# A change to a kernel

A Trainium2 kernel in raw Bass. Each change is traced through the code before it is run; then its result is given, and at the end why.

## The inputs

From the reference program:

~~~python
kernel_name = 'mk_lm_tower_d1_tok_ids768_r4_eb8435'
~~~

The reference program's inputs, by name, type and shape:

~~~text
x: int32 [4, 1024]
mask_BS_i2_0: int32 [4, 1024]
L0_tok_token_table: float32 [8000, 192]
L0_tok_segm_table: float32 [3, 192]
L0_attn_ln_w: float32 [192]
L0_attn_w_comp: float32 [192, 128]
L0_attn_w_qkv: float32 [128, 576]
L0_attn_w_reso: float32 [128, 48]
L0_attn_qn_w: float32 [16]
L0_attn_kn_w: float32 [16]
L0_attn_w_outgate: float32 [128, 192]
L0_attn_head_decay: float32 [12]
L0_attn_temperature: float32 [1]
L0_attn_w_proj: float32 [192, 192]
L0_attn_memn_w: float32 [192]
L0_attn_ffn_ln_w: float32 [192]
L0_attn_w1: float32 [192, 512]
L0_attn_w2: float32 [192, 512]
L0_attn_w3: float32 [512, 192]
L0_ffn_gate_w: float32 [192, 16]
L0_ffn_gate_b: float32 [16]
L0_ffn_fc1_w: float32 [16, 192, 384]
L0_ffn_fc1_b: float32 [16, 384]
L0_ffn_ln_w: float32 [16, 384]
L0_ffn_ln_b: float32 [16, 384]
L0_ffn_fc2_w: float32 [16, 384, 192]
L0_ffn_fc2_b: float32 [16, 192]
~~~

## The kernel

This version passes the check below. Parts that the changes do not touch are left out, as marked.

~~~python
from collections import namedtuple
from contextlib import ExitStack
import numpy as np
import concourse.bass as bass
from concourse import mybir
ALU = mybir.AluOpType
ACT = mybir.ActivationFunctionType
AX = mybir.AxisListType
F32 = mybir.dt.float32
F16 = mybir.dt.float16
I32 = mybir.dt.int32
U32 = mybir.dt.uint32
P = 128
NB, L, D = 4, 1024, 192
NT = NB * L // P
NG = L // P
G = NB
HD = D // 2
VOCAB, NSEG = 8000, 3
LAT, H, DH = 128, 12, 16
DV = DH + 1
HID = 512
E, FH = 16, 384
# ... lines 24 to 29 left out
CHUNKS = 4
META = CHUNKS * P
XW = META + 2 * TOPK + 2
HI1 = D - P
LO, HIS, ONES = P, P + D, P + D + 2 * (D - P)
PACKED = ((0, 0, P), (0, 1, P), (1, 0, P), (2, 2, P), (3, 3, HI1 + 2))
PI = float(np.pi)
PRIME = 4
WS = 64.0
HS = 16.0
def done(i, n=1, k=0):
    return i * n + k + 1 + PRIME
def prev(i, n=1):
    return i * n + PRIME
# ... lines 44 to 56 left out
        def tile(behind):
            m = k - behind
            if isinstance(q, int) and not 0 <= q * width + m < tiles:
                return None
            return q * width + m, m % width, q + m // width
# ... lines 62 to 84 left out
def program(nc, x, seg, tok_table, seg_table, ln_w, w_comp, w_qkv, w_reso, qn_w, kn_w, w_outgate,
# ... lines 86 to 89 left out
    with ExitStack() as top:
        def sbuf(ctx, name, shape, dt=F32):
            return ctx.enter_context(nc.sbuf_tensor(name, shape, dt))
# ... lines 93 to 101 left out
        def prime(eng, *ss):
            for s in ss:
                eng.sem_inc(s, PRIME)
        bank = [top.enter_context(nc.psum_tensor(f"bank{k}", [P, 512], F32)) for k in range(8)]
# ... lines 106 to 116 left out
        W1 = sbuf(top, "W1", [P, E, 4, FH], F16)
        W2 = sbuf(top, "W2", [P, E, 2, FK, D], F16)
        with ExitStack() as att:
            latT = sbuf(att, "latT", [P, 2, NT * P], F16)
            gates = sbuf(att, "gates", [P, NT, H])
            scale = sbuf(att, "scale", [P, NG, 2 * H])
# ... lines 123 to 125 left out
            with ExitStack() as emb:
                params = sbuf(emb, "params", [P, NT, 4 * H])
                wcomp = sbuf(emb, "wcomp", [HD, 2, LAT])
                wreso = sbuf(emb, "wreso", [P, 4 * H])
                pos = sbuf(emb, "pos", [P, NG, D])
                temp = sbuf(emb, "temp", [P, 1])
# ... lines 132 to 134 left out
                prepare(nc, sbuf, sems, prime, bank, locals())
            attend(nc, sbuf, sems, prime, bank, locals())
# ... lines 137 to 140 left out
        ffn(nc, sbuf, sems, prime, bank, locals())
        experts(nc, sbuf, sems, prime, bank, locals())
        release_sems()
def halves(w):
    return w.rearrange("(k d) n -> d k n", k=2)
def prepare(nc, sbuf, sems, prime, bank, v):
    v = named("Shared", v)
    NS = NB * NSEG
    PER = 2
    STEPS = NG + 3
    n1, n2 = 2 * FH, FK * D
    with ExitStack() as ctx:
# ... lines 153 to 170 left out
        cols = sbuf(ctx, "cols", [HD, 2, 2])
# ... lines 172 to 184 left out
        xT = sbuf(ctx, "xT", [HD, 2, G * P])
        latS = sbuf(ctx, "latS", [P, G * P])
        def lat_stage(part, first, parts, n):
            return v.latT[0:parts, part, first * G * P:first * G * P + 2 * n].bitcast(F32)
        wqkv = lat_stage(0, 2, P, 4 * D)
        wpr = lat_stage(1, 2, HD, 2 * D).rearrange("d (k n) -> d k n", k=2)
        def raw1(e, c):
            if e == E - 2:
                return lat_stage(c, 6, P, FH)
            if e == E - 1:
                return late[:, c * FH:(c + 1) * FH]
            return v.W1[:, e + PER, 2 * c:2 * c + 2].rearrange("d a n -> d (a n)").bitcast(F32)
        bias_at = slice(96, 96 + E)
        bias_raw = [v.W1[bias_at, k, 3].bitcast(F32) for k in range(2)]
        bias_half = [v.W1[bias_at, 2 + k, 3].rearrange("e (a n) -> e a n", a=2) for k in range(2)]
        def raw2(e):
            if e >= E - 2:
                k = e - (E - 2)
                a = late[:, n1 + k * n2:n1 + (k + 1) * n2]
# ... lines 204 to 209 stand in the diff
                 "ld_seg", "ld_b2", "ld_b1", "b1_hi", "b1_lo", "b1_put",
                 "ld_p0", "ld_p1", "ld_p2", "ld_p3", "ld_p4", "ld_p5", "ld_p6", "ld_e14", "ld_e15",
# ... lines 212 to 225 stand in the diff
        def pipeline(step):
            for n in range(STEPS):
                def tile(behind):
                    i = n - behind
                    return (i, i % 2, i // 2) if 0 <= i < NG else None
                step(tile, n)
        def pair(q):
            return range(PER * q, PER * q + PER) if 0 <= q < E // PER else ()
        def wait_raw(eng, e):
            if e < E - 2:
                eng.wait_ge(ld_pair[e // PER], PER * 4 * 16)
# ... lines 237 to 239 left out
        def _(sp):
            for k, a in enumerate((v.x, v.seg)):
                sp.dma_start(id_rows[:, k, :].bitcast(I32), a.rearrange("b (c p) -> (b c) p", p=P)).then_inc(s.ld_ids, 16)
            sp.dma_start(v.mats[:], v.c_mats).then_inc(s.ld_mats, 16)
            sp.dma_start(v.rows[:], v.c_rows.broadcast_to([P, 256])).then_inc(s.ld_mats, 16)
            sp.wait_ge(s.seg_clear, 1)
            for b in range(NB):
                sp.dma_start(v.segw[b * NSEG:(b + 1) * NSEG, b, :], v.seg_table).then_inc(s.ld_seg, 16)
# ... lines 248 to 254 stand in the diff
                    sp.dma_start(raw1(e, 1)[part * HI1:(part + 1) * HI1], v.fc1_w[e][P:D]).then_inc(sem, 16)
# ... lines 256 to 263 stand in the diff
                load(e, ld_pair[q])
                if e == 2 * PER:
                    sp.dma_start(v.B2[:], v.fc2_b).then_inc(s.ld_b2, 16)
# ... lines 267 to 269 left out
                    sp.dma_start(wpr, halves(v.w_proj)).then_inc(s.ld_wl, 16)
                    sp.dma_start(wqkv[:, 0:3 * D], v.w_qkv).then_inc(s.ld_wl, 16)
                    sp.dma_start(wqkv[:, 3 * D:], v.w_outgate).then_inc(s.ld_wl, 16)
            sp.wait_ge(s.early_ok, 1)
            sp.wait_ge(s.rope_ok, 4)
# ... lines 275 to 282 stand in the diff
        @block.gpsimd
        def _(pool):
            prime(pool, *own["pool"])
# ... lines 286 to 288 left out
            def gather(c, slot):
                for b in range(NB):
                    pool.indirect_dma_start(
                        tok[:, slot, b, :], None, v.tok_table,
                        bass.IndirectOffsetOnAxis(ap=v.tok_id[:, c, b:b + 1], axis=0)).then_inc(
                            (s.tok0, s.tok1)[slot], 16)
            def diagonals(q):
                for e in pair(q):
                    if e >= 2 * PER:
                        pool.wait_ge(s.raw2_read, e - 2 * PER + 1)
# ... lines 299 to 311 stand in the diff
                pool.wait_ge(s.xs_ok, prev(i, G))
                pool.tensor_scalar(va[:], var, 1e-5, None, ALU.add).then_inc(s.va_ok, 1)
                pool.wait_ge(s.va_ok, done(i))
                pool.tensor_tensor(rs[:], va[:], v.neghalf[:, 0:G], ALU.pow).then_inc(s.rs_ok, 1)
                pool.wait_ge(s.rs_ok, done(i))
                pool.tensor_tensor(r2[:], rs[:], rs[:], ALU.mult).then_inc(s.r2_ok, 1)
                pool.wait_ge(s.r2_ok, done(i))
                pool.tensor_tensor(m2[:], r2[:], var, ALU.mult).then_inc(s.m2_ok, 1)
                wait_alone(pool, s.m2_ok, done(i))
                pool.tensor_scalar(m2e[:], m2[:], 1e-6, None, ALU.add).then_inc(s.m2e_ok, 1)
                pool.wait_ge(s.m2e_ok, done(i))
                pool.tensor_tensor(p2[:], m2e[:], v.neghalf[:, 0:G], ALU.pow).then_inc(s.p2_ok, 1)
# ... lines 324 to 327 left out
            pool.wait_ge(s.cols_ok, 1)
# ... lines 329 to 331 left out
            for k in range(2):
                for c in range(2):
                    pool.tensor_tensor(v.rope[:, k, c], cs[:, k],
                                       qkn[:, c:c + 1, :].broadcast_to([P, NG, DH]),
                                       ALU.mult).then_inc(s.rope_ok, 1)
            for c in range(NG):
                norm(c)
                if c + 2 < NG:
# ... lines 340 to 346 stand in the diff
            prime(act, *own["act"])
            bc = lambda a, n: a.rearrange("(o n) -> o n", o=1).broadcast_to([P, n])
            for k, a in enumerate((v.ln_w, v.memn_w, v.ffn_ln_w)):
                act.dma_start(col_rows[2 * k:2 * k + 2, :], a.rearrange("(k d) -> k d", k=2)).then_inc(s.ld_cols, 16)
            for k, a in enumerate((v.eln_w, v.eln_b)):
                act.dma_start(ln_rows[:, k, :], a.rearrange("e (k p) -> (e k) p", p=P)).then_inc(s.ld_ln, 16)
            act.dma_start(v.lpos[:], v.c_lpos).then_inc(s.ld_small, 16)
            act.dma_start(dec[:, 0, :], bc(v.head_decay, H)).then_inc(s.ld_small, 16)
            act.dma_start(v.temp[:], bc(v.temperature, 1)).then_inc(s.ld_small, 16)
            for k, a in enumerate((v.qn_w, v.kn_w)):
                act.dma_start(qkn[:, k, :], bc(a, DH)).then_inc(s.ld_rope, 16)
            act.wait_ge(s.seg_turned, 1)
            for k in range(2):
                act.activation(hotT[:, k * 4 * P:(k + 1) * 4 * P], bank[6 + k][0:NS, :], ACT.Copy).then_inc(s.hot_ok, 1)
            def decays():
                act.wait_ge(s.ld_small, 3 * 16)
                act.activation(dec[:, 1, :], dec[:, 0, :], ACT.Tanh, scale=0.5).then_inc(s.tanh_ok, 1)
                act.wait_ge(s.decay_in, 1)
# ... lines 365 to 388 stand in the diff
            def second_scaled(q):
                for e in pair(q):
                    wait_raw(act, e)
                    act.wait_ge(s.raw2_read, e + 1)
                    act.wait_ge(s.cols_ok, 1)
                    w = raw2(e)
                    for k in range(FK):
                        ins = act.activation(w[:, k, :], w[:, k, :], ACT.Copy, scale=lnw[:, e, k:k + 1])
                    ins.then_inc(s.w2_scaled, 1)
            def second_hi(q):
                for e in pair(q):
                    act.wait_ge(s.centred, e + 1)
                    if e >= PER:
                        act.wait_ge(s.w2_lo, e - PER + 1)
                    act.activation(v.W2[:, e, 0], raw2(e), ACT.Copy, scale=WS).then_inc(s.w2_hi, 1)
            def step(tile, n):
                if tile(2):
# ... lines 406 to 412 stand in the diff
                        wait_alone(act, s.p2_ok, done(i))
                        act.wait_ge(s.xT_mm, prev(i))
# ... lines 415 to 423 stand in the diff
                    act.wait_ge(s.lat_kept, prev(i))
                    act.wait_ge(s.par_mm, prev(i))
                    act.activation(latS[:], bank[4][:], ACT.Silu).then_inc(s.lat_ok, 1)
                    wait_alone(act, s.lat_ok, done(i))
# ... lines 428 to 448 stand in the diff
            pe.wait_ge(s.ld_mats, 2 * 16)
            for k in range(2):
                pe.wait_ge(s.ids_clean, k + 1)
                pe.transpose(bank[4][:, k * NT:(k + 1) * NT], idf[:, k, :], v.ident[0:NT, 0:NT]).then_inc(s.id_turned, 1)
# ... lines 453 to 455 left out
            for k in range(2):
                pe.transpose(bank[3][:, k * m:(k + 1) * m], ln_rows[:, k, :], v.ident[0:m, 0:m])
            pe.transpose(bank[3][0:HD, 2 * m:2 * m + 6], col_rows, v.ident[0:6, 0:6]).then_inc(s.col_turned, 1)
            pe.wait_ge(s.seg_ok, 1)
            for c in range(NG):
                mm = pe.transpose(bank[6 + c // 4][0:NS, (c % 4) * P:(c % 4 + 1) * P],
# ... lines 462 to 465 left out
            def bias_sums(q):
                for e in pair(q):
                    pe.wait_ge(s.diag_ok, e + 1)
                    wait_raw(pe, e)
                    w = raw2(e)
                    for k in range(FK):
                        mm = pe.matmul(bank[7][0:E, 0:D], diag[:, e % (2 * PER), k, :], w[:, k, :],
                                       start=(e == 0 and k == 0), stop=(e == E - 1 and k == FK - 1))
                    mm.then_inc(s.raw2_read, 1)
            def column_sums(q):
                for e in pair(q):
                    pe.wait_ge(s.w2_scaled, e + 1)
                    if q:
                        pe.wait_ge(s.centred, PER * q)
                    w = raw2(e)
                    for k in range(FK):
                        mm = pe.matmul(bank[6][:, (e % PER) * D:(e % PER + 1) * D], v.ones, w[:, k, :],
                                       start=(k == 0), stop=(k == FK - 1))
                    mm.then_inc(s.col_sum, 1)
            def step(tile, n):
                if tile(0):
                    i = tile(0)[0]
                    pe.wait_ge(s.h_ok, prev(i, 2))
                    for k in range(2):
                        mm = pe.matmul(bank[k][:, 0:2 * D], hotT[:, i * P:(i + 1) * P],
                                       v.segw[:, 2 * k:2 * k + 2, :].rearrange("s b d -> s (b d)"),
                                       start=True, stop=True)
# ... lines 493 to 508 stand in the diff
                        pe.wait_ge(s.ld_reso, 16)
                    pe.wait_ge(s.lat_ok, done(i))
                    pe.wait_ge(s.par_ok, prev(i))
                    for b in range(G):
# ... lines 513 to 530 stand in the diff
            prime(dve, *own["dve"])
            m = [0]
            def link(ins):
                m[0] += 1
                ins.then_inc(s.chain, 1)
                dve.wait_ge(s.chain, m[0])
            dve.wait_ge(s.ld_ids, 2 * 16)
            for k, size in enumerate((VOCAB, NSEG)):
# ... lines 539 to 542 left out
                dve.sem_inc(s.ids_clean, 1)
            def by_group(k):
                return bank[4][:, k * NT:(k + 1) * NT].rearrange("p (b c) -> p c b", b=NB)
# ... lines 546 to 550 left out
            dve.sem_inc(s.seg_ok, 1)
            link(dve.tensor_copy(v.ident16[:], v.ident))
            dve.tensor_tensor(eye[:], v.rows[:, 0:E].rearrange("p (o e) -> p o e", o=1).broadcast_to([P, E, E]),
                              v.rows[:, 0:E].rearrange("p (e o) -> p e o", o=1).broadcast_to([P, E, E]),
                              ALU.is_equal).then_inc(s.eye_ok, 1)
            dve.wait_ge(s.col_turned, 1)
            w = 2 * E * FK
# ... lines 558 to 567 stand in the diff
                link(dve.tensor_scalar(dec[:, 2, :], dec[:, 2, :], 1e-5, 0.999, ALU.max, ALU.min))
                dve.tensor_scalar(dec[:, 4, :], dec[:, 2, :], -1.0, 1.0, ALU.mult, ALU.add).then_inc(s.decay_in, 1)
                dve.wait_ge(s.ln_ok, 1)
# ... lines 571 to 576 stand in the diff
                link(dve.tensor_scalar(v.scale[:, :, 0:H], dfe, 1e-5, None, ALU.mult))
                link(dve.tensor_scalar(dfe, df, 1e-8, None, ALU.add))
                link(dve.reciprocal(dfe, dfe))
                dt_b = dec[:, 4:5, :].broadcast_to([P, NG, H])
                link(dve.tensor_tensor(v.scale[:, :, H:], dfe, dt_b, ALU.mult))
                dve.sem_inc(s.early_ok, 1)
            def fold_attention():
                dve.wait_ge(s.ld_wl, 3 * 16)
                for k in range(2):
                    link(dve.tensor_scalar(wpr[:, k], wpr[:, k], cols[:, 1, k:k + 1], 0.5 * WS, ALU.mult, ALU.mult))
                for hi, lo, w, scale in ((v.wproj[:, 0], v.wproj[:, 1], wpr, 1.0),
                                         (v.wlat[:, 0], v.wlat[:, 1], wqkv, WS)):
                    link(dve.tensor_scalar(hi, w, scale, None, ALU.mult))
                    link(dve.scalar_tensor_tensor(lo, w, scale, hi, ALU.mult, ALU.subtract))
# ... lines 591 to 608 stand in the diff
                    dve.scalar_tensor_tensor(v.W2[:, e, 1], raw2(e), WS, v.W2[:, e, 0],
                                             ALU.mult, ALU.subtract).then_inc(s.w2_lo, 1)
            def step(tile, n):
                if tile(0):
                    i, slot, turn = tile(0)
                    t = tok[:, slot]
                    if i == 0:
                        dve.wait_ge(s.ld_pos, 16)
# ... lines 617 to 627 stand in the diff
                    for b in range(G):
                        dve.tensor_scalar(row(v.x1buf, i * G + b), row(v.hbuf, i * G + b), mv[:, b, 0:1], rs[:, b:b + 1],
                                          ALU.subtract, ALU.mult).then_inc(s.x_ok, 1)
                if tile(0):
                    i, slot, turn = tile(0)
                    t = tok[:, slot]
                    dve.wait_ge(s.pos_add, done(i))
                    dve.wait_ge(s.seg_mm, done(i))
                    for k in range(2):
                        dve.tensor_tensor(v.hbuf[:, i * G + 2 * k:i * G + 2 * k + 2, :], t[:, 2 * k:2 * k + 2, :],
                                          bank[k][:, 0:2 * D].rearrange("p (b d) -> p b d", b=2),
                                          ALU.add).then_inc(s.h_ok, 1)
                    wait_alone(dve, s.h_ok, done(i, 2, 1))
                    for b in range(G):
                        dve.bn_stats(stat[:, b, :], row(v.hbuf, i * G + b)).then_inc(s.stats, 1)
                    wait_alone(dve, s.m2_ok, prev(i))
                    wait_alone(dve, s.x_ok, prev(i, G))
# ... lines 645 to 656 stand in the diff
                    dve.tensor_copy(v.params[:, i * G:(i + 1) * G, :],
                                    bank[5][:, 0:G * 4 * H].rearrange("p (b n) -> p b n", b=G)).then_inc(s.par_ok, 1)
                if tile(2):
                    i = tile(2)[0]
                    dve.wait_ge(s.lat_hi, done(i))
                    if i == 2:
                        dve.wait_ge(s.wl_ok, 1)
# ... lines 664 to 702 stand in the diff
    v = named("Shared", v)
    NQ = 2 * H
    HB = H // 4
    hf = DH // 2
    with ExitStack() as ctx:
# ... lines 708 to 710 left out
        qn = sbuf(ctx, "qn", [P, 2, H, DH])
        t1 = sbuf(ctx, "t1", [P, 2, H, DH])
# ... lines 713 to 717 left out
        vaug = sbuf(ctx, "vaug", [P, NB, H, 2 * DH])
        og = sbuf(ctx, "og", [P, NB, D])
        qkT = sbuf(ctx, "qkT", [P, 2, HB * P])
        att = sbuf(ctx, "att", [P, 4, HB * P])
        state = sbuf(ctx, "state", [P, NB, HB * 4, 2 * DH])
# ... lines 723 to 750 left out
        def _(pool):
# ... lines 752 to 762 left out
            def step(tile):
# ... lines 764 to 775 left out
                if tile(0):
                    n, b, i = tile(0)
                    pool.wait_ge(s.a_zero, 6)
                    pool.wait_ge(s.a_o, done(n) - NB)
# ... lines 780 to 782 left out
                    pool.tensor_scalar(ms[:], ssum[:], 1.0 / DH, 1e-6 * WS * WS, ALU.mult, ALU.add).then_inc(s.a_ms, 1)
# ... lines 784 to 793 left out
        def _(act):
            prime(act, *own["act"])
            def step(tile):
                if tile(2):
# ... lines 798 to 800 left out
                    act.activation(qkT[:, 0, :], TQ[:, 0:HB * P], ACT.Copy).then_inc(s.a_qT, 1)
                    act.wait_ge(s.a_T, done(n))
                    act.activation(qkT[:, 1, :], TK[:, 0:HB * P], ACT.Copy).then_inc(s.a_kT, 1)
                if tile(3):
# ... lines 805 to 810 left out
                    act.activation(op[:, 0, :], on[:], ACT.Copy, scale=orn[:, 0:1]).then_inc(s.a_ohi, 1)
# ... lines 812 to 822 left out
                if tile(3):
# ... lines 824 to 826 left out
                    act.activation(oT[:].rearrange("p c n -> p (c n)"), half_bank(RB, 4 * P)[0:HD, :],
                                   ACT.Copy).then_inc(s.a_oTs, 1)
                if tile(0):
                    n, b, i = tile(0)
                    act.wait_ge(s.a_vaug, done(n))
                    act.wait_ge(s.a_upd, done(n) - NB)
                    act.activation(og[:, b], VO[:, D:2 * D], ACT.Tanh, scale=0.5 / WS).then_inc(s.a_tanh, 1)
                if tile(2):
# ... lines 835 to 837 left out
                    act.activation(outT[:], OB[:, 0:HB * P], ACT.Copy).then_inc(s.a_outs, 1)
            pipeline(act, step)
        @block.tensor
        def _(pe):
# ... lines 842 to 860 left out
            def step(tile):
                if tile(2):
# ... lines 863 to 883 left out
                    pe.wait_ge(s.a_state, done(n) - NB)
# ... lines 885 to 930 left out
        def _(dve):
# ... lines 932 to 944 left out
            def step(tile):
# ... lines 946 to 995 left out
                if tile(3):
                    n, b, i = tile(3)
                    dve.wait_ge(s.a_ohi, done(n))
                    dve.scalar_tensor_tensor(op[:, 1, :], on[:], orn[:, 0:1], op[:, 0, :],
                                             ALU.mult, ALU.subtract).then_inc(s.a_olo, 1)
# ... lines 1001 to 1009 left out
                if tile(0):
                    n, b, i = tile(0)
                    dve.wait_ge(s.a_vo, done(n))
                    dve.wait_ge(s.a_o, done(n) - NB)
                    dve.tensor_tensor(vaug[:, b, :, 0:DH], VO[:, 0:D].rearrange("p (h d) -> p h d", d=DH),
                                      v.gates[:, bass.ds(n, 1), :].rearrange("p o (h u) -> p (o h) u", u=1)
                                      .broadcast_to([P, H, DH]), ALU.mult).then_inc(s.a_vaug, 1)
# ... lines 1017 to 1035 left out
def ffn(nc, sbuf, sems, prime, bank, v):
    v = named("Shared", v)
    NH = HID // P
    with ExitStack() as ctx:
# ... lines 1040 to 1063 left out
        before = sbuf(ctx, "before", [P, G, E])
# ... lines 1065 to 1097 left out
        def _(sp):
            sp.dma_start(raw12[:, :, 0:HID], halves(v.w1)).then_inc(s.ld_w12, 16)
            sp.dma_start(raw12[:, :, HID:], halves(v.w2)).then_inc(s.ld_w12, 16)
            sp.dma_start(raw3[:], v.w3.rearrange("(k p) n -> p k n", p=P)).then_inc(s.ld_f, 16)
            sp.dma_start(rawg[:, 0], v.gate_w[0:P]).then_inc(s.ld_f, 16)
            for part in range(2):
                sp.dma_start(rawg[part * HI1:(part + 1) * HI1, 1], v.gate_w[P:D]).then_inc(s.ld_f, 16)
            sp.dma_start(gbias[:], v.gate_b.rearrange("(o n) -> o n", o=1)).then_inc(s.ld_f, 16)
            sp.wait_ge(s.f_gb, 2)
            for k in range(2):
                sp.dma_start(gw[HI1 + k:HI1 + k + 1, 3, :], gbias16[:, k]).then_inc(s.ld_gb, 16)
# ... lines 1109 to 1115 left out
            for store in f_store:
                sp.wait_ge(store, dma_done(NG // 2 - 1))
        @block.gpsimd
        def _(pool):
# ... lines 1120 to 1123 left out
            def step(tile):
                if tile(0):
# ... lines 1126 to 1129 left out
                    pool.wait_ge(s.f_xl, prev(i, G))
                    pool.tensor_tensor(frn[:], fms[:], v.neghalf[:, 0:G], ALU.pow).then_inc(s.f_rn, 1)
                if tile(2):
# ... lines 1133 to 1136 left out
                    pool.wait_ge(s.f_xf, prev(i, G))
# ... lines 1138 to 1148 left out
            for send in f_send:
                pool.wait_ge(send, (NG // 2 * NS + 1) * 16)
        @block.scalar
        def _(act):
            prime(act, *own["act"])
            def fold_w12():
                act.wait_ge(s.ld_w12, 2 * 16)
                for k in range(2):
                    act.activation(w12[:, 0, k, :], raw12[:, k, :], ACT.Copy,
                                   scale=v.fcol[:, k:k + 1]).then_inc(s.f_w12_hi, 1)
            def fold_w3():
                act.wait_ge(s.ld_f, 5 * 16)
                act.activation(w3s[:, 0], raw3[:], ACT.Copy, scale=WS)
                for k in range(2):
                    ins = act.activation(gw[:, 2 * k, :], rawg[:, k, :], ACT.Copy, scale=WS)
                ins.then_inc(s.f_w3_hi, 1)
            def squares(i):
                for b in range(G):
                    act.wait_ge(s.f_ms, prev(i))
# ... lines 1168 to 1170 left out
            def scaled(i):
                for b in range(G):
                    wait_alone(act, s.f_rn, done(i))
                    act.wait_ge(s.f_xT, prev(i))
                    act.activation(xn[:, 0, b, :], row(v.x1buf, i * G + b), ACT.Copy,
                                   scale=frn[:, b:b + 1]).then_inc(s.f_xh, 1)
            def hidden(i, k):
                act.wait_ge(s.f_ab, done(i, NH, k))
                act.wait_ge(s.f_u, done(i, NH, k - 2))
                act.activation(act_a[:, k % 2, :], (A0, A1)[k % 2][:], ACT.Silu, scale=1.0 / WS).then_inc(s.f_silu, 1)
            def hidden_hi(i, k):
                act.wait_ge(s.f_u, done(i, NH, k))
                act.wait_ge(s.f_w3, prev(i, 2))
                act.activation(up[:, 0, k, :], u[:, k % 2, :], ACT.Copy).then_inc(s.f_uh, 1)
            def step(tile):
# ... lines 1186 to 1191 left out
                if tile(2):
                    i, half, j = tile(2)
                    act.wait_ge(f_send[half], j * (16 * G * TOPK) + 16)
                    act.wait_ge(f_store[half], prev(j, 16))
                    act.wait_ge(s.f_xf, done(i, G, G - 1))
                    act.activation(xp[:, half, :, 0:P], xf[:, :, 0:P], ACT.Copy)
                    for k in range(2):
                        ins = act.activation(xp[:, half, :, HIS + k * HI1:HIS + (k + 1) * HI1], xf[:, :, P:D], ACT.Copy)
                    ins.then_inc(s.f_hi, 1)
# ... lines 1201 to 1211 left out
                if tile(2):
                    i, half, j = tile(2)
                    act.wait_ge(s.f_fT, done(i))
                    act.wait_ge(s.f_gate, prev(i))
                    for a, src in enumerate((XA, XB)):
                        ins = act.activation(xfT[:, 2 * a:2 * a + 2].rearrange("d c n -> d (c n)"),
                                             half_bank(src, 8 * P), ACT.Copy)
                    ins.then_inc(s.f_fTs, 1)
                if tile(0):
                    i = tile(0)[0]
                    act.wait_ge(s.f_xT, done(i))
                    act.wait_ge(s.f_ab, prev(i, NH))
                    for a, src in enumerate((A0, B0)):
                        ins = act.activation(xnT[:, a].rearrange("d c n -> d (c n)"), half_bank(src, 8 * P)[0:HD, :],
                                             ACT.Copy)
                    ins.then_inc(s.f_xTs, 1)
# ... lines 1228 to 1231 left out
        def _(pe):
# ... lines 1233 to 1241 left out
            def hidden(i, k):
                pe.wait_ge(s.f_u, done(i, NH, k - 2))
                for n, dst in enumerate(((A0, A1)[k % 2], (B0, B1)[k % 2])):
                    cols = slice(n * HID + k * P, n * HID + (k + 1) * P)
# ... lines 1246 to 1261 left out
            def step(tile):
# ... lines 1263 to 1296 left out
                if tile(1):
# ... lines 1298 to 1302 left out
                    pe.wait_ge(s.f_h, prev(i, 2))
# ... lines 1304 to 1321 left out
        def _(dve):
# ... lines 1323 to 1334 left out
            def fold_w12():
                dve.wait_ge(s.ld_w12, 2 * 16)
                for k in range(2):
                    dve.wait_ge(s.f_w12_hi, k + 1)
                    dve.scalar_tensor_tensor(w12[:, 1, k, :], raw12[:, k, :], v.fcol[:, k:k + 1], w12[:, 0, k, :],
                                             ALU.mult, ALU.subtract).then_inc(s.f_w12_lo, 1)
            def fold_w3():
# ... lines 1342 to 1344 left out
                for k, r in enumerate((slice(0, P), slice(0, HI1))):
                    ins = dve.scalar_tensor_tensor(gw[r, 2 * k + 1, :], rawg[r, k, :], WS, gw[r, 2 * k, :],
                                                   ALU.mult, ALU.subtract)
                ins.then_inc(s.f_w3_lo, 1)
                dve.tensor_scalar(gbias16[:, 0], gbias[:], WS, None, ALU.mult).then_inc(s.f_gb, 1)
                dve.wait_ge(s.f_gb, 1)
                dve.scalar_tensor_tensor(gbias16[:, 1], gbias[:], WS, gbias16[:, 0],
                                         ALU.mult, ALU.subtract).then_inc(s.f_gb, 1)
            def scaled_lo(i):
                dve.wait_ge(s.f_rn, done(i))
                for b in range(G):
                    dve.wait_ge(s.f_xh, done(i, G, b))
                    dve.scalar_tensor_tensor(xn[:, 1, b, :], row(v.x1buf, i * G + b), frn[:, b:b + 1], xn[:, 0, b, :],
                                             ALU.mult, ALU.subtract).then_inc(s.f_xl, 1)
# ... lines 1359 to 1364 left out
            def hidden_lo(i, k):
                dve.wait_ge(s.f_uh, done(i, NH, k))
                dve.tensor_tensor(up[:, 1, k, :], u[:, k % 2, :], up[:, 0, k, :], ALU.subtract).then_inc(s.f_ul, 1)
# ... lines 1368 to 1371 left out
            def choose(i, half):
# ... lines 1373 to 1392 left out
                dve.wait_ge(s.f_rank, prev(i))
# ... lines 1394 to 1420 left out
            def step(tile):
                if tile(2):
                    i, half, j = tile(2)
                    for k in range(2):
                        dve.wait_ge(s.f_w3, done(i, 2, k))
                        hh = v.hbuf[:, bass.ds(i * G + 2 * k, 2), :]
                        dve.scalar_tensor_tensor(hh, (Y0, Y1)[k][:, 0:2 * D].rearrange("p (b d) -> p b d", b=2),
                                                 1.0 / WS, hh, ALU.mult, ALU.add).then_inc(s.f_h, 1)
# ... lines 1429 to 1438 left out
                if tile(2):
                    i, half, j = tile(2)
                    dve.wait_ge(s.f_rs, done(i))
                    dve.wait_ge(s.f_lo, prev(i))
                    for b in range(G):
                        dve.tensor_scalar(xf[:, b, :], row(v.hbuf, i * G + b), mv[:, b, 0:1], rs[:, b:b + 1],
                                          ALU.subtract, ALU.mult).then_inc(s.f_xf, 1)
# ... lines 1446 to 1448 left out
                if tile(2):
# ... lines 1450 to 1452 left out
                    dve.tensor_tensor(xp[:, half, :, LO + P:LO + D], xf[:, :, P:D], xp[:, half, :, HIS:HIS + HI1],
                                      ALU.subtract).then_inc(s.f_lo, 1)
# ... lines 1455 to 1472 left out
def experts(nc, sbuf, sems, prime, bank, v):
    v = named("Shared", v)
    with ExitStack() as ctx:
# ... lines 1476 to 1506 left out
        xT = sbuf(ctx, "exT", [P, 2, CHUNKS, P], F16)
# ... lines 1508 to 1561 left out
        STEPS = max(merges) + 1
# ... lines 1563 to 1754 left out
        def _(act):
            prime(act, *own["act"])
            def merge(t):
# ... lines 1758 to 1760 left out
                for k in range(2):
                    act.activation(yk[:, m, k, :], yk[:, m, k, :], ACT.Copy, scale=w3[:, t, k:k + 1]).then_inc(s.c_w, 1)
# ... lines 1763 to 1802 left out
            def link(ins):
                n_link[0] += 1
                ins.then_inc(s.t_chain, 1)
                dve.wait_ge(s.t_chain, n_link[0])
# ... lines 1807 to 2018 left out
~~~

## The check

Each version is built for the chip and then run in the instruction-level simulator with its race detector on. The run must end, and the outputs must be finite and agree with the reference within bounds. A version can fail by a data race, a semaphore race, a deadlock, NaN or inf, wrong values, a read of memory that it has not written, or a refusal by the build. The simulator fills memory that was never written with NaN and refuses most reads of bytes that still belong to an earlier tile.

## Change 1, to the kernel above

~~~diff
--- before.py
+++ after.py
@@ -204,6 +204,7 @@
             else:
                 a = v.W2[:, e + PER].rearrange("p a k d -> p (a k d)").bitcast(F32)
             return a.rearrange("p (k d) -> p k d", k=FK)
+        parts = ((0, NG - 1), (NG - 1, NG))
         th = tok[:].rearrange("p s b d -> p (s b d)").rearrange("p (n k) -> p n k", k=4)
         ph, amp = (xs[:].rearrange("p b d -> p (b d)")[:, k * NT * H:(k + 1) * NT * H] for k in range(2))
         s = sems("seg_clear", "ld_ids", "ld_mats", "ld_small", "ld_rope", "ld_cols", "ld_ln", "ld_pos", "ld_wc", "ld_reso", "ld_wl",
@@ -212,14 +213,14 @@
                  "ids_clean", "id_turned", "col_turned", "seg_turned", "hot_ok", "tok_ok", "seg_ok", "cols_ok",
                  "early_ok", "wl_ok", "eye_ok", "diag_ok", "rope_ok", "chain",
                  "decay_in", "tanh_ok", "ln_ok", "df_in", "df_ok",
-                 "raw2_read", "w2_scaled", "col_sum", "centred", "w2_hi", "w2_lo", "w1_in", "w1_hi", "w1_lo", "w1_lov", "b2_ok",
+                 "raw2_read", "w2_scaled", "col_sum", "centred", "w2_hi", "w2_lo", "w1_hi", "w1_lo", "wc_ok", "b2_ok",
                  "tok0", "tok1", "seg_mm", "pos_add", "h_ok", "stats", "moments", "va_ok", "rs_ok",
-                 "r2_ok", "m2_ok", "m2e_ok", "p2_ok", "x_ok", "xs_ok", "xT_mm", "xT_a", "xT_v", "lat_mm",
+                 "r2_ok", "m2_ok", "m2e_ok", "p2_ok", "x_ok", "xs_ok", "xT_mm", "xT_a", "lat_mm",
                  "lat_ok", "lat_hi", "lat_kept", "par_mm", "par_ok",
-                 "g_tanh", "g_phase", "g_sin", "g_cos", "g_chain", "g_prod", "g_sig", "g_ok")
+                 "g_tanh", "g_phase", "g_sin", "g_prod", "g_sig")
         ld_pair = (s.ld_p0, s.ld_p1, s.ld_p2, s.ld_p3, s.ld_p4, s.ld_p5, s.ld_p6)
         own = dict(
-            dve=(s.pos_add, s.h_ok, s.stats, s.moments, s.x_ok, s.xT_v, s.lat_kept, s.par_ok),
+            dve=(s.pos_add, s.h_ok, s.stats, s.moments, s.x_ok, s.lat_kept, s.par_ok),
             act=(s.xs_ok, s.xT_a, s.lat_ok, s.lat_hi), pe=(s.seg_mm, s.xT_mm, s.lat_mm, s.par_mm),
             pool=(s.va_ok, s.rs_ok, s.r2_ok, s.m2_ok, s.m2e_ok, s.p2_ok))
         block = ctx.enter_context(nc.Block())
@@ -248,7 +249,6 @@
             for k in range(2):
                 sp.dma_start(cs[:, k], v.c_rope[k].rearrange("(c p) d -> p c d", p=P)).then_inc(s.ld_rope, 16)
             sp.dma_start(v.pos[:], v.c_pos.rearrange("(c p) d -> p c d", p=P)).then_inc(s.ld_pos, 16)
-            sp.dma_start(v.wcomp[:], halves(v.w_comp)).then_inc(s.ld_wc, 16)
             def load(e, sem):
                 sp.dma_start(raw1(e, 0), v.fc1_w[e][0:P]).then_inc(sem, 16)
                 for part in range(2):
@@ -256,8 +256,11 @@
                 sp.dma_start(raw2(e), v.fc2_w[e].rearrange("(k p) n -> p k n", p=P)).then_inc(sem, 16)
             for e in range(E - 2):
                 q = e // PER
+                if e == 0:
+                    sp.wait_ge(s.tok0, NB * 16)
+                if e == PER:
+                    sp.dma_start(v.wcomp[:], halves(v.w_comp)).then_inc(s.ld_wc, 16)
                 if e == 2 * PER:
-                    sp.wait_ge(s.tok0, NB * 16)
                     sp.wait_ge(s.tok1, NB * 16)
                 if e >= 4 * PER and e % PER == 0:
                     sp.wait_ge(s.w1_hi, PER * (q - 3))
@@ -275,8 +278,7 @@
             for e in (E - 2, E - 1):
                 load(e, (s.ld_e14, s.ld_e15)[e - (E - 2)])
             sp.wait_ge(s.b1_lo, 1)
-            sp.wait_ge(s.w1_lo, E // PER)
-            sp.wait_ge(s.w1_lov, E // PER)
+            sp.wait_ge(s.w1_lo, E)
             for k in range(2):
                 sp.dma_start(v.W1[HI1 + k:HI1 + k + 1, :, 3, :], v.W1[bias_at, 2 + k, 3]).then_inc(s.b1_put, 16)
             sp.wait_ge(s.b1_put, 2 * 16)
@@ -299,13 +301,6 @@
                     pool.tensor_tensor(diag[:, e % (2 * PER)], eye[:, e:e + 1, :].broadcast_to([P, FK, E]),
                                        lnb[:, e, :].rearrange("p (k o) -> p k o", o=1).broadcast_to([P, FK, E]),
                                        ALU.mult).then_inc(s.diag_ok, 1)
-            def first_lo(q):
-                for e in pair(q)[0:1]:
-                    pool.wait_ge(s.w1_hi, e + 1)
-                    for c, r in enumerate((slice(0, P), slice(0, HI1))):
-                        ins = pool.tensor_tensor(v.W1[r, e, 2 * c + 1, :], raw1(e, c)[r], v.W1[r, e, 2 * c, :],
-                                                 ALU.subtract)
-                    ins.then_inc(s.w1_lo, 1)
             def norm(i):
                 var = mv[:, :, 1]
                 wait_alone(pool, s.moments, done(i, G, G - 1))
@@ -340,7 +335,6 @@
                     pool.wait_ge(s.h_ok, done(c, 2, 1))
                     gather(c + 2, c % 2)
                 diagonals(c + 2)
-                first_lo(c)
             pool.wait_ge(s.rope_ok, 4)
         @block.scalar
         def _(act):
@@ -365,24 +359,17 @@
                 act.activation(dec[:, 3, :], dec[:, 2, :], ACT.Ln).then_inc(s.ln_ok, 1)
                 act.wait_ge(s.df_in, 1)
                 act.activation(df, df, ACT.Exp).then_inc(s.df_ok, 1)
-            def first_scaled(q):
+            def first_hi(q):
                 for e in pair(q):
                     wait_raw(act, e)
+                    if q:
+                        act.wait_ge(s.w1_lo, e - PER + 1)
                     for c in range(2):
-                        ins = act.activation(raw1(e, c), raw1(e, c), ACT.Copy, scale=WS)
-                    ins.then_inc(s.w1_in, 1)
-            def first_hi(q):
-                for e in pair(q):
-                    act.wait_ge(s.w1_in, e + 1)
-                    if q:
-                        act.wait_ge((s.w1_lo, s.w1_lov)[e % PER], q)
-                    for c in range(2):
-                        ins = act.activation(v.W1[:, e, 2 * c, :], raw1(e, c), ACT.Copy)
+                        ins = act.activation(v.W1[:, e, 2 * c, :], raw1(e, c), ACT.Copy, scale=WS)
                     ins.then_inc(s.w1_hi, 1)
             def bias_hi():
                 act.wait_ge(s.ld_b1, 2 * 16)
-                act.wait_ge(s.w1_lo, 1)
-                act.wait_ge(s.w1_lov, 1)
+                act.wait_ge(s.w1_lo, PER)
                 for k in range(2):
                     ins = act.activation(bias_half[0][:, k], bias_raw[k], ACT.Copy, scale=WS)
                 ins.then_inc(s.b1_hi, 1)
@@ -406,7 +393,11 @@
                     i = tile(2)[0]
                     act.wait_ge(s.xT_mm, done(i))
                     act.wait_ge(s.lat_mm, prev(i))
-                    act.activation(xT[:, 0, :], bank[2][0:HD, :], ACT.Copy).then_inc(s.xT_a, 1)
+                    for k in range(2):
+                        ins = act.activation(xT[:, k, :], bank[2 + k][0:HD, :], ACT.Copy)
+                    ins.then_inc(s.xT_a, 1)
+                if n == STEPS - 2:
+                    tanh_of(*parts[0])
                 if tile(1):
                     i = tile(1)[0]
                     for b in range(G):
@@ -415,9 +406,8 @@
                         act.wait_ge(s.x_ok, done(i, G, b))
                         act.activation(xs[:, b, :], row(v.x1buf, i * G + b), ACT.Copy,
                                        scale=p2[:, b:b + 1]).then_inc(s.xs_ok, 1)
-                first_scaled(n)
-                second_scaled(n)
-                first_hi(n)
+                first_hi(n - 1)
+                second_scaled(n - 1)
                 if tile(2):
                     i = tile(2)[0]
                     act.wait_ge(s.lat_mm, done(i))
@@ -428,21 +418,34 @@
                     if i == 2:
                         act.wait_ge(s.wl_ok, 1)
                     if i == 6:
-                        act.wait_ge(s.w1_lo, E // PER)
+                        act.wait_ge(s.w1_lo, E)
                     act.activation(v.latT[:, 0, i * (G * P):(i + 1) * (G * P)], latS[:], ACT.Copy).then_inc(s.lat_hi, 1)
-                second_hi(n - 1)
-                if n == 0:
-                    decays()
+                second_hi(n - 2)
                 if n == 3:
                     bias_hi()
+            def tanh_of(lo, hi):
+                act.wait_ge(s.par_ok, done(hi - 1))
+                act.wait_ge(s.h_ok, done(NG - 1, 2, 1))
+                act.activation(th[:, lo * G * H:hi * G * H].rearrange("p n k -> p (n k)"),
+                               v.params[:, lo * G:hi * G].rearrange("p t n -> p (t n)"),
+                               ACT.Tanh, scale=0.5).then_inc(s.g_tanh, 1)
+            def sine(k):
+                lo, hi = parts[k]
+                act.wait_ge(s.g_phase, k + 1)
+                a = ph[:, lo * G * H:hi * G * H]
+                act.activation(a, a, ACT.Sin, scale=PI / 4).then_inc(s.g_sin, 1)
+            def squash(k):
+                lo, hi = parts[k]
+                act.wait_ge(s.g_prod, k + 1)
+                a = amp[:, lo * G * H:hi * G * H]
+                act.activation(a, a, ACT.Tanh, scale=v.temp[:, 0:1]).then_inc(s.g_sig, 1)
+            decays()
             pipeline(step)
-            act.wait_ge(s.par_ok, done(NG - 1))
-            act.activation(th.rearrange("p n k -> p (n k)"), v.params[:].rearrange("p t n -> p (t n)"),
-                           ACT.Tanh, scale=0.5).then_inc(s.g_tanh, 1)
-            act.wait_ge(s.g_phase, 1)
-            act.activation(ph, ph, ACT.Sin, scale=PI / 4).then_inc(s.g_sin, 1)
-            act.wait_ge(s.g_prod, 1)
-            act.activation(amp, amp, ACT.Tanh, scale=v.temp[:, 0:1]).then_inc(s.g_sig, 1)
+            sine(0)
+            tanh_of(*parts[1])
+            sine(1)
+            squash(0)
+            squash(1)
         @block.tensor
         def _(pe):
             prime(pe, *own["pe"])
@@ -493,16 +496,14 @@
                     mm.then_inc(s.seg_mm, 1)
                 if tile(2):
                     i = tile(2)[0]
-                    if i == 0:
-                        pe.wait_ge(s.cols_ok, 1)
                     pe.wait_ge(s.xT_a, prev(i))
-                    pe.wait_ge(s.xT_v, prev(i))
                     for b in range(G):
                         pe.wait_ge(s.xs_ok, done(i, G, b))
                         for k in range(2):
                             mm = pe.transpose(bank[2 + k][0:HD, b * P:(b + 1) * P], xs[:, b, k * HD:(k + 1) * HD],
                                               v.ident)
                     mm.then_inc(s.xT_mm, 1)
+                column_sums(n - 2)
                 if tile(3):
                     i = tile(3)[0]
                     if i == 0:
@@ -513,18 +514,16 @@
                         mm = pe.matmul(bank[5][:, b * 4 * H:(b + 1) * 4 * H], latS[:, b * P:(b + 1) * P], v.wreso[:],
                                        start=True, stop=True)
                     mm.then_inc(s.par_mm, 1)
-                if n == 0:
-                    bias_sums(0)
-                bias_sums(n + 1)
+                bias_sums(n)
                 if tile(2):
                     i = tile(2)[0]
+                    if i == 0:
+                        pe.wait_ge(s.wc_ok, 1)
                     pe.wait_ge(s.xT_a, done(i))
-                    pe.wait_ge(s.xT_v, done(i))
                     pe.wait_ge(s.lat_ok, prev(i))
                     for k in range(2):
                         mm = pe.matmul(bank[4][:], v.wcomp[:, k, :], xT[:, k, :], start=(k == 0), stop=(k == 1))
                     mm.then_inc(s.lat_mm, 1)
-                column_sums(n)
             pipeline(step)
         @block.vector
         def _(dve):
@@ -558,10 +557,12 @@
             link(dve.tensor_copy(lnT[:].rearrange("p a n -> p (a n)"), bank[3][:, 0:w]))
             link(dve.tensor_copy(cols[:].rearrange("d a k -> d (a k)"), bank[3][0:HD, w:w + 4]))
             link(dve.tensor_scalar(v.fcol[:], bank[3][0:HD, w + 4:w + 6], WS, None, ALU.mult))
-            dve.wait_ge(s.ld_wc, 16)
-            for k in range(2):
-                link(dve.tensor_scalar(v.wcomp[:, k], v.wcomp[:, k], cols[:, 0, k:k + 1], None, ALU.mult))
             dve.sem_inc(s.cols_ok, 1)
+            def fold_comp():
+                dve.wait_ge(s.ld_wc, 16)
+                for k in range(2):
+                    link(dve.tensor_scalar(v.wcomp[:, k], v.wcomp[:, k], cols[:, 0, k:k + 1], None, ALU.mult))
+                dve.sem_inc(s.wc_ok, 1)
             def decays():
                 dve.wait_ge(s.tanh_ok, 1)
                 link(dve.tensor_scalar(dec[:, 2, :], dec[:, 1, :], 0.325, 0.625, ALU.mult, ALU.add))
@@ -571,6 +572,7 @@
                 logd = dec[:, 3:4, :].broadcast_to([P, NG, H])
                 lp = v.lpos[:, 0:NG].rearrange("p (c o) -> p c o", o=1).broadcast_to([P, NG, H])
                 dve.tensor_tensor(df, logd, lp, ALU.mult).then_inc(s.df_in, 1)
+            def decay_scales():
                 dve.wait_ge(s.df_ok, 1)
                 link(dve.tensor_scalar(dfe, df, 1e-37, None, ALU.max))
                 link(dve.reciprocal(dfe, dfe))
@@ -591,18 +593,18 @@
                 dve.sem_inc(s.wl_ok, 1)
             def centre(q):
                 for e in pair(q):
-                    dve.wait_ge(s.col_sum, e + 1)
+                    dve.wait_ge(s.col_sum, PER * (q + 1))
                     total = bank[6][:, (e % PER) * D:(e % PER + 1) * D].rearrange(
                         "p (o n) -> p o n", o=1).broadcast_to([P, FK, D])
                     dve.scalar_tensor_tensor(raw2(e), total, -1.0 / FH, raw2(e),
                                              ALU.mult, ALU.add).then_inc(s.centred, 1)
             def first_lo(q):
-                for e in pair(q)[1:2]:
+                for e in pair(q):
                     dve.wait_ge(s.w1_hi, e + 1)
                     for c, r in enumerate((slice(0, P), slice(0, HI1))):
-                        ins = dve.tensor_tensor(v.W1[r, e, 2 * c + 1, :], raw1(e, c)[r], v.W1[r, e, 2 * c, :],
-                                                ALU.subtract)
-                    ins.then_inc(s.w1_lov, 1)
+                        ins = dve.scalar_tensor_tensor(v.W1[r, e, 2 * c + 1, :], raw1(e, c)[r], WS,
+                                                       v.W1[r, e, 2 * c, :], ALU.mult, ALU.subtract)
+                    ins.then_inc(s.w1_lo, 1)
             def second_lo(q):
                 for e in pair(q):
                     dve.wait_ge(s.w2_hi, e + 1)
@@ -617,11 +619,6 @@
                     dve.wait_ge((s.tok0, s.tok1)[slot], (turn + 1) * (NB * 16))
                     dve.tensor_tensor(t, t, v.pos[:, i:i + 1, :].broadcast_to([P, G, D]),
                                       ALU.add).then_inc(s.pos_add, 1)
-                if tile(2):
-                    i = tile(2)[0]
-                    dve.wait_ge(s.xT_mm, done(i))
-                    dve.wait_ge(s.lat_mm, prev(i))
-                    dve.tensor_copy(xT[:, 1, :], bank[3][0:HD, :]).then_inc(s.xT_v, 1)
                 if tile(1):
                     i = tile(1)[0]
                     dve.wait_ge(s.rs_ok, done(i))
@@ -645,12 +642,17 @@
                     for b in range(G):
                         wait_alone(dve, s.stats, done(i, G, b))
                         dve.bn_aggr(mv[:, b, :], stat[:, b, :]).then_inc(s.moments, 1)
-                second_lo(n - 2)
-                centre(n - 1)
+                second_lo(n - 3)
+                centre(n - 2)
+                first_lo(n - 1)
                 if n == 0:
-                    decays()
+                    decay_scales()
                 if n == 1:
+                    fold_comp()
+                if n == 2:
                     fold_attention()
+                if n == STEPS - 1:
+                    phase_of(0)
                 if tile(3):
                     i = tile(3)[0]
                     dve.wait_ge(s.par_mm, done(i))
@@ -664,39 +666,49 @@
                     group_cols = slice(i * (G * P), (i + 1) * (G * P))
                     dve.tensor_tensor(v.latT[:, 1, group_cols], latS[:], v.latT[:, 0, group_cols],
                                       ALU.subtract).then_inc(s.lat_kept, 1)
-                first_lo(n)
                 if n == 4:
                     dve.wait_ge(s.b1_hi, 1)
                     for k in range(2):
                         ins = dve.scalar_tensor_tensor(bias_half[1][:, k], bias_raw[k], WS, bias_half[0][:, k],
                                                        ALU.mult, ALU.subtract)
                     ins.then_inc(s.b1_lo, 1)
+            def span_of(k):
+                return slice(parts[k][0] * G * H, parts[k][1] * G * H)
+            def phase_of(k):
+                c = span_of(k)
+                dve.wait_ge(s.g_tanh, k + 1)
+                dve.wait_ge(s.xT_mm, done(NG - 1))
+                dve.tensor_tensor(ph[:, c], th[:, c, 1], th[:, c, 3], ALU.subtract).then_inc(s.g_phase, 1)
+                link(dve.tensor_scalar(amp[:, c], th[:, c, 2], 1.0, None, ALU.add))
+                link(dve.scalar_tensor_tensor(amp[:, c], th[:, c, 0], 1.0, amp[:, c], ALU.add, ALU.mult))
+            def product_of(k):
+                c = span_of(k)
+                dve.wait_ge(s.g_sin, k + 1)
+                link(dve.tensor_tensor(ph[:, c], ph[:, c], ph[:, c], ALU.mult))
+                link(dve.tensor_scalar(ph[:, c], ph[:, c], -0.25, 0.125, ALU.mult, ALU.add))
+                dve.tensor_tensor(amp[:, c], amp[:, c], ph[:, c], ALU.mult).then_inc(s.g_prod, 1)
+            def gates_of(k):
+                c = span_of(k)
+                lo, hi = parts[k]
+                places = v.gates[:, lo * G:hi * G]
+                dve.wait_ge(s.g_sig, k + 1)
+                link(dve.tensor_scalar(amp[:, c], amp[:, c], 0.6 / WS, 0.5 / WS, ALU.mult, ALU.add))
+                link(dve.tensor_scalar(places.rearrange("p t h -> p (t h)"), amp[:, c], 0.05 / WS, 0.95 / WS,
+                                       ALU.max, ALU.min))
+                by_place = places.rearrange("p (c b) h -> p c b h", b=NB)
+                key_scale = v.scale[:, lo:hi, H:].rearrange("p c (o h) -> p c o h", o=1).broadcast_to(
+                    [P, hi - lo, NB, H])
+                link(dve.tensor_tensor(by_place, by_place, key_scale, ALU.mult))
+            decays()
             pipeline(step)
+            product_of(0)
+            phase_of(1)
             dve.wait_ge(s.ld_b2, 16)
             dve.wait_ge(s.raw2_read, E)
             dve.tensor_tensor(v.B2[:], bank[7][0:E, 0:D], v.B2[:], ALU.add).then_inc(s.b2_ok, 1)
-            dve.wait_ge(s.g_tanh, 1)
-            dve.tensor_tensor(ph, th[:, :, 1], th[:, :, 3], ALU.subtract).then_inc(s.g_phase, 1)
-            dve.tensor_scalar(amp, th[:, :, 2], 1.0, None, ALU.add).then_inc(s.g_chain, 1)
-            dve.wait_ge(s.g_chain, 1)
-            dve.scalar_tensor_tensor(amp, th[:, :, 0], 1.0, amp, ALU.add, ALU.mult).then_inc(s.g_chain, 1)
-            dve.wait_ge(s.g_sin, 1)
-            dve.tensor_tensor(ph, ph, ph, ALU.mult).then_inc(s.g_cos, 1)
-            dve.wait_ge(s.g_cos, 1)
-            dve.tensor_scalar(ph, ph, -0.25, 0.125, ALU.mult, ALU.add).then_inc(s.g_cos, 1)
-            dve.wait_ge(s.g_cos, 2)
-            dve.wait_ge(s.g_chain, 2)
-            dve.tensor_tensor(amp, amp, ph, ALU.mult).then_inc(s.g_prod, 1)
-            dve.wait_ge(s.g_sig, 1)
-            dve.tensor_scalar(amp, amp, 0.6 / WS, 0.5 / WS, ALU.mult, ALU.add).then_inc(s.g_chain, 1)
-            dve.wait_ge(s.g_chain, 3)
-            dve.tensor_scalar(v.gates[:].rearrange("p t h -> p (t h)"), amp, 0.05 / WS, 0.95 / WS,
-                              ALU.max, ALU.min).then_inc(s.g_chain, 1)
-            dve.wait_ge(s.g_chain, 4)
-            by_place = v.gates[:].rearrange("p (c b) h -> p c b h", b=NB)
-            key_scale = v.scale[:, :, H:].rearrange("p c (o h) -> p c o h", o=1).broadcast_to([P, NG, NB, H])
-            dve.tensor_tensor(by_place, by_place, key_scale, ALU.mult).then_inc(s.g_ok, 1)
-            dve.wait_ge(s.g_ok, 1)
+            product_of(1)
+            gates_of(0)
+            gates_of(1)
             dve.wait_ge(s.b2_ok, 1)
             dve.wait_ge(s.w2_lo, E)
 def attend(nc, sbuf, sems, prime, bank, v):
~~~

### Trace

1. Inventory, in diff order.
   - `parts = ((0, 7), (7, 8))` is added.
   - Semaphores: `w1_in`, `w1_lov`, `xT_v`, `g_cos`, `g_chain`, `g_ok` go and `wc_ok` comes.
   - sp: `tok0` wait moves to e==0, the `wcomp` load to e==2, and the final wait becomes `w1_lo >= E`.
   - pool: `first_lo` is removed.
   - act: `first_scaled` is removed and the scale folded into `first_hi`. xT takes banks 2 and 3. Expert stages move one step later. `decays` moves before the pipeline. Tanh, sine and squash are split in two parts.
   - PE: the `cols_ok` wait on bank 3 is removed, `wc_ok` gates the `wcomp` matmul, `column_sums(n-2)` and `bias_sums(n)`.
   - dve: `fold_comp`, `decay_scales`, `centre` wait, full `first_lo`, and split gate chains.

2. Does bank 3 lose its guard? dve reads bank 3 into `lnT`, `cols`, `fcol`, each through `link`, which waits for completion. PE's first transpose into banks 2 and 3 waits for `xs_ok`. Act makes `xs` only after `x_ok`, which dve issues after those links. The chain dve, act, PE orders the bank.

3. `wcomp` is written by its DMA, folded by dve at n==1 after `ld_wc`, and read by PE at n==2 after `wc_ok`. Can sp be stuck? Its wait is `tok0 >= 64`. The gathers need token ids, which need `ld_ids` and `ld_mats`, issued earlier. `cols_ok` no longer depends on `ld_wc`, so even a gather behind pool's `cols_ok` wait is not circular. The lines placing the first gathers are left out. `gather(2)` adds to `tok0` only after group 0's `h_ok`, itself after dve's wait for 64, so it cannot fake the first 64.

4. Staging of W1. `raw1(e)` lies in `W1[:, e+2]`. `first_hi` for e=2 writes over `raw1(0)` and waits `w1_lo >= 1`; e=3 waits 2; e=15 waits 14. `first_lo` writes block 2c+1 only after `w1_hi >= e+1`, so it inherits that order. The arithmetic is fp16(64·raw), then 64·raw minus it: a power of two, hence the same values as the in-place scaling. All `w1_lo` increments come from dve, so the counts name a unique expert.

5. Bias bytes: `bias_half` sits in W1 entries 2 and 3, block 3, partitions 96 to 111, over `raw1(0)` and `raw1(1)`. Act waits `w1_lo >= 2` first. `first_lo` with c=1 touches partitions 0 to 63 only, and `first_hi` touches blocks 0 and 2. dve's n==4 part waits `b1_hi`, issued at act n==3. sp copies after `b1_lo` and `w1_lo >= 16`.

6. Staging of W2 at step n: PE `bias_sums(n)`, act `second_scaled(n-1)`, PE `column_sums(n-2)`, dve `centre(n-2)`, act `second_hi(n-2)`, dve `second_lo(n-3)`. With STEPS = 11 the last pair 7 runs at n = 7, 8, 9, 9, 9, 10, all inside range. `second_hi` for e waits `w2_lo >= e-1`, protecting `raw2(e-2)`.

7. Bank 6: `centre` now waits `col_sum >= 2(q+1)`, so both sums of a pair end before dve reads. PE's next pair waits `centred >= 2q`. PE and dve never share the bank at once. The second sum's start flag clears bits of a finished group only. In bank 7 `bias_sums` starts once and dve reads after `raw2_read >= 16`.

8. Is there a cycle? Trip n=0: act passes `decays` via dve's `decays`: `tanh_ok`, `decay_in`, `ln_ok`, `df_in`, `df_ok`, each issued before the peer blocks on its reply. n=1: act `first_hi(0)` needs raw pair 0, and dve `first_lo(0)` follows. sp at e=8 needs `w1_hi >= 2`, given by act n=1, before `fold_attention` at dve n=2. The exact `ld_wl` place is left out, but the old pair (act n=0, dve n=1) has the same offset. Largest loop wait is `w1_hi >= 6` at e=12, act n=3, ahead of `bias_hi` there.

9. Middle trip n=5. dve: `second_lo(2)` needs act n=4; `centre(3)` needs PE `column_sums(3)`, which needs act `second_scaled(3)` at n=4; `first_lo(4)` needs act `first_hi(4)`, which needs `w1_lo` from dve n=4. Pool `diagonals(c+2)` waits for `bias_sums(c)` at PE step c, and that diagonal was prepared two rounds before. No wait points forward.

10. n=8: act before `lat_hi` i=6 waits `w1_lo >= 16`. dve `first_lo(7)` comes earlier in its step 8 than its own `lat_hi` wait, and act `first_hi(7)` is already issued. Raw 14 in latT groups 6 and 7 is therefore finished before being overwritten.

11. n=9: act `tanh_of(0, 7)` waits `par_ok >= 11` (6+1+4) and `h_ok >= 20`. dve step 9 reaches `par_ok` for i=6 after `centre(7)`, which needs PE `column_sums(7)` and act n=8 only. It is met. `th` overlays `tok`, 1536 words; all its readers ended with `h_ok` 20. Part 0 reads params 0 to 27 while dve later writes 28 to 31, which is disjoint.

12. n=10: `phase_of(0)` waits `g_tanh >= 1` and `xT_mm >= 12`, so the last transposes have finished reading `xs`, which holds `ph` (words 0 to 383) and `amp` (384 to 767). Then act does sine(0), tanh(1), sine(1), squash(0), squash(1). dve does product(0), phase(1), B2, product(1), gates(0), gates(1). Each wait meets an increment already reachable: `g_sin` 1 precedes phase(1); `par_ok` for i=7 is issued in dve n=10; `g_phase` 2 releases sine(1); `g_sin` 2 releases product(1).

13. Inside those chains, dependent dve operations are linked; the Vector queue alone would not protect a same-engine read, as the Trainium skill's VectorE page states under its DRAIN warning. `ph` returns through act's `g_sin`. The gate shapes are [128,7,4,12] and [128,1,4,12], and `v.scale` was filled at n==0 with links.

14. xT: act copies banks 2 and 3, incrementing on the second. Per the Trainium skill's TensorE page, ScalarE's queue is strict FIFO. PE reads after `xT_a` and reuses the banks after `xT_a` as well; `lat_mm` guards the overwrite. ScalarE may read PSUM.

15. `df`, `dfe`, `dec` and `late` are declared in omitted lines. `early_ok` still follows the last dve use of `df`, `dfe` and `dec`, and act's Exp raises `df_ok`. Whether `df` shares bytes touched between `decays` and `decay_scales` is not printed.

16. Nested functions `tanh_of` and `phase_of` are defined before `pipeline(step)` runs, so the names resolve. No printed use of a removed semaphore remains.

17. Weighing: no fault found. The riskiest new access is the early tanh into `th` over `tok`, closed by `act.wait_ge(s.h_ok, done(NG - 1, 2, 1))`, with `phase_of` closed by the `xT_mm` wait. A pass is forecast, with the hidden aliasing of `df` the remaining doubt.

Verdict before the run: it passes the check (chance of passing: 83 in 100).

### Result

The version passed the check. It also gave the right result on a Trainium2 chip.

## Why change 1 passed

A near version failed with a data race:

~~~text
PsumBankConflict: PSUM bank conflict (core 0): DVE READ(bank6) and the earlier PE WRITE(bank6) both use PSUM bank 6, partitions 0-31, and nothing orders them: the earlier instruction is PE instruction #45 and engine DVE is only synchronized with PE instructions through #42.
Prior Instruction I-991 :  PE Matmult out=[dt.float32@bank6_set+192:[[512, 128], [1, 192]]] in=[dt.float32@W2_set+2112:[[9216, 128], [1, 192]], dt.float32@mats_set+384:[[512, 128], [1, 128]]] start_tensor_calc=False stop_tensor_calc=True tile_size=(128, 128) tile_position=(0, 0)  update:S[col_sum]++1
[cut]
~~~

From that version to this one:

~~~diff
--- before.py
+++ after.py
@@ -594,5 +594,5 @@
             def centre(q):
                 for e in pair(q):
-                    dve.wait_ge(s.col_sum, e + 1)
+                    dve.wait_ge(s.col_sum, PER * (q + 1))
                     total = bank[6][:, (e % PER) * D:(e % PER + 1) * D].rearrange(
                         "p (o n) -> p o n", o=1).broadcast_to([P, FK, D])
~~~

Bank 6 was the easiest place to break. `column_sums` puts the even expert of a pair in columns 0 to 191 and the odd expert in 192 to 383; `centre` reads them on the Vector engine.

In the passing kernel, `column_sums(n)` closed PE's step and `centre(n - 1)` ran a step later. By then the Vector engine had waited on `seg_mm` (or, for the last pair, `xT_mm`) from PE work issued after both sums, so `e + 1` was enough. The change puts `column_sums(n - 2)` behind that step's `seg_mm` and `xT_mm` work and `centre(n - 2)` in the same step, and drops the Vector wait on `xT_mm`. Those waits no longer cover the odd sum.

The near version's message shows this. The PE write is at `bank6_set+192`, the odd expert's half, and updates `col_sum`. The Vector engine was synchronized only through #42, while the write is #45; the reader is likely the even expert's `centre`. Separate columns do not help: the Trainium skill's PSUM page makes bank × quadrant the unit of collision.

`dve.wait_ge(s.col_sum, PER * (q + 1))` waits for both sums. In the other direction, `pe.wait_ge(s.centred, PER * q)` holds the next pair's writes until both reads end.

The trace in hindsight. The forecast was right. Step 7 decided it: it saw that both sums end before the read. It did not say which ordering the old placement had supplied, and step 17 named the tanh over `tok` as the riskiest access, though the near version broke at bank 6.

Step 4 is false where it says "`raw1(e)` lies in `W1[:, e+2]`" without limit: that holds for e up to 13; expert 14 is staged in `latT` and expert 15 in `late`. Its wait counts are right. Step 8 misplaces the decay work: both `decays()` calls run before the pipeline, and only `decay_scales`, which holds the Vector wait on `df_ok`, runs at n==0; its conclusion stands.

Steps 3, 8 and 15 leaned on left-out lines (placement of the first gathers, place of the `ld_wl` loads, bytes of `df`). The pass shows no fault there in the simulator, and the chip run gave the right result.

To carry over. When producer and consumer stages of a software pipeline are moved into the same step, check whether an unrelated wait used to order them, and make the consumer wait for every write to the shared PSUM bank and quadrant that does not itself wait for the consumer's read, not just the write to its own columns.
